# A change to a kernel

A Trainium2 kernel in raw Bass. Each change is traced through the code before it is run; then its result is given, and at the end why.

## The inputs

From the reference program:

~~~python
kernel_name = 'mk_adaln_ffn_d1_seqx_r4_bf0c65'
~~~

The reference program's inputs, by name, type and shape:

~~~text
x: float32 [32, 64, 1024]
cond_128: float32 [32, 128]
fside_S_0: float32 [64]
L0_cond_weight: float32 [64, 16, 9]
L0_cond_c_weight: float32 [64, 128]
L0_ffn_A_w: float32 [512, 1024]
L0_ffn_B_w: float32 [1024, 512]
L0_ffn_Wq_w: float32 [16, 1024]
L0_ffn_keys: float32 [64, 16]
~~~

## The kernel

This version passes the check below. Lines that stand in the diff are not repeated here, as marked.

~~~python
from contextlib import ExitStack
import concourse.bass as bass
from concourse import mybir
ALU = mybir.AluOpType
ACT = mybir.ActivationFunctionType
F32 = mybir.dt.float32
F32R = mybir.dt.float32r
P = 128
# ... lines 9 to 20 stand in the diff
JQ = J + RD
HB = JQ // 2
E = 64
RANK = 8
JC = J // P
D = 128
SMALL_CW, SMALL_C, SMALL_B, SMALL_K = 0, 64, 96, 100
SMALL = 164
def adaln_ffn(nc, x_blocks, x_rows, conv_w, a_wq, b_w, small, out):
    with ExitStack() as ctx:
        def sb(name, shape, dt=F32):
            return ctx.enter_context(nc.sbuf_tensor(name, shape, dt))
        def ps(name, shape):
            return ctx.enter_context(nc.psum_tensor(name, shape, F32))
# ... lines 35 to 49 stand in the diff
        h_lo = sb("h_lo", [P, 2, R, P], F32R)
# ... lines 51 to 57 stand in the diff
        cw = sb("cw", [P, 2 * NG, R, CI])
        u = sb("u", [P, 2 * NG, 32])
        z_g = sb("z_g", [P, 2, J])
        zt_hi = sb("zt_hi", [P, 2, JC, P], F32R)
        zt_lo = sb("zt_lo", [P, 2, JC, P], F32R)
        q_s = sb("q_s", [P, P])
        q_t = sb("q_t", [P, P])
        sc = sb("sc", [P, E])
        sc_a = sb("sc_a", [P, E])
        sc_b = sb("sc_b", [P, E])
        top_a = sb("top_a", [P, 8])
        top_b = sb("top_b", [P, 8])
        neg_max = sb("neg_max", [P, 1])
        e_all = sb("e_all", [P, E])
# ... lines 72 to 82 stand in the diff
        s_ident = sem("s_ident")
        s_w = [sem(f"s_w{k}") for k in range(2)]
        s_x0 = [sem(f"s_x0{g}") for g in range(NG)]
        s_x1 = [sem(f"s_x1{g}") for g in range(NG)]
        s_xb = [sem(f"s_xb{k}") for k in range(XB)]
        s_xn = [sem(f"s_xn{k}") for k in range(XN)]
        s_a = [sem(f"s_a{r}") for r in range(R)]
        s_b = [sem(f"s_b{c}") for c in range(JC)]
        s_small = sem("s_small")
        s_st = [sem(f"s_st{k}") for k in range(XN)]
        s_whi = sem("s_whi")
# ... lines 94 to 100 stand in the diff
        s_hhi = sem("s_hhi")
        s_hlo = sem("s_hlo")
        s_ahi = sem("s_ahi")
        s_alo = sem("s_alo")
        s_bhi = sem("s_bhi")
        s_blo = sem("s_blo")
        s_cw = sem("s_cw")
        s_up = sem("s_up")
        s_u = sem("s_u")
        s_zq = sem("s_zq")
        s_z = sem("s_z")
        s_q = sem("s_q")
        s_qz = sem("s_qz")
        s_ahd = sem("s_ahd")
        s_qtp = sem("s_qtp")
        s_qt = sem("s_qt")
        s_scp = sem("s_scp")
        s_nm = sem("s_nm")
        s_e = sem("s_e")
        s_dve = sem("s_dve")
        s_alone = sem("s_alone")
        s_zg = sem("s_zg")
        s_ztp = sem("s_ztp")
        s_zthi = sem("s_zthi")
        s_ztlo = sem("s_ztlo")
        s_out = sem("s_out")
        s_added = sem("s_added")
        block = ctx.enter_context(nc.Block())
        STEPS = 7
        A_DVE = (5, 7)
# ... lines 131 to 147 stand in the diff
            if t == NT - 1:
                return ((p_out[:, 0, :], 0, 512), (p_out[:, 1, 0:256], 512, 768), (p_z[:, 0, 0:256], 768, 1024))
            return ((p_out[:, 0, :], 0, 512), (p_out[:, 1, :], 512, 1024))
        @block.sync
        def _(sp):
            def load_blocks(t):
# ... lines 154 to 163 stand in the diff
                    sp.wait_ge(s_added, 2 * t + k + 1)
# ... lines 165 to 173 stand in the diff
            load_blocks(3)
            for c in range(JC):
# ... lines 176 to 185 stand in the diff
                    load_rows(i + 1)
            store(NT - 2)
            store(NT - 1)
            for k in range(XN):
                last = NT - XN + k
                sp.wait_ge(s_st[k], 32 * (last // XN) + 16 * len(parts(last)))
        @block.gpsimd
        def _(pool):
            nc.gpsimd.memset(ones[:], 1.0).then_inc(s_ones, 1)
            nc.gpsimd.memset(ident[:], 0.0).then_inc(s_iz, 1)
            nc.gpsimd.memset(q_s[:], 0.0).then_inc(s_qz, 1)
            pool.wait_ge(s_iz, 1)
            nc.gpsimd.affine_select(out=ident[:], in_=ident[:], compare_op=ALU.not_equal, fill=1.0, base=0,
                                    pattern=[[-1, P]], channel_multiplier=1).then_inc(s_ident, 1)
# ... lines 200 to 224 stand in the diff
                    act.wait_ge(s_u, 1)
                if t >= 2:
# ... lines 227 to 235 stand in the diff
                    act.wait_ge(s_z, t - 1)
                high(h_hi[:, t % 2], h_t[:], s_hhi)
            def split_a(r):
                act.wait_ge(s_a[r], 16)
                high(a_hi[:, r, :], a_raw[:, r, :], s_ahi)
            def split_b(c):
                act.wait_ge(s_b[c], 16)
                high(b_hi[:, c, :], b_raw[:, c, :], s_bhi)
            def split_z(t):
                act.wait_ge(s_ztp, t + 1)
                if t >= 2:
                    act.wait_ge(s_out, 2 * (t - 1))
                high(zt_hi[:, t % 2], p_t[:].rearrange("j (c t) -> j c t", c=JC), s_zthi)
            def take_q(i):
                act.wait_ge(s_zq, i + 1)
                if i == 0:
                    act.wait_ge(s_qz, 1)
                if i >= 1:
                    act.wait_ge(s_qtp, i)
# ... lines 255 to 261 stand in the diff
            act.dma_start(sm[:], small).then_inc(s_small, 16)
            split_w(0)
            split_x(0, 0)
            split_x(0, 1)
            split_x(1, 0)
            split_x(1, 1)
            add_u(0, 0)
            add_u(0, 1)
            split_x(2)
            split_h(0)
            for r in A_ACT:
                split_a(r)
            add_u(1, 0)
            add_u(1, 1)
            split_x(3)
            add_u(2, 0)
            add_u(2, 1)
            take_q(0)
            copy_q(0)
            split_h(1)
            add_u(3, 0)
            add_u(3, 1)
            exp(0)
            split_x(4)
            split_b(0)
            split_h(2)
            take_q(1)
            split_b(1)
            copy_q(1)
            split_b(2)
            split_b(3)
            take_q(2)
            exp(1)
            split_z(0)
            copy_q(2)
            for i in range(2, NT):
                if i == 2:
                    split_h(3)
                else:
# ... lines 301 to 337 stand in the diff
                        pe.wait_ge(s_hhi, t + 1)
                        if t == 1:
                            pe.wait_ge(s_hc, 2 * NG)
                        if t == 2:
                            pe.wait_ge(s_zg, 2)
                        if t >= 3:
                            pe.wait_ge(s_zg, 2 * t)
                    if k == 1 and 1 in banks:
                        pe.wait_ge(s_hlo, t + 1)
                h, a = ((h_hi, a_hi), (h_lo, a_hi), (h_hi, a_lo))[k]
                for r in chunks:
                    if t == 0 and k == 0:
                        pe.wait_ge(*a_hi_done(r))
                    if t == 0 and k == 2:
                        pe.wait_ge(s_alo, r + 1)
                    for b in banks:
                        mm = nc.tensor.matmul(z_bank(t, b)[:, 0:HB], h[:, t % 2, r, :], a[:, r, b * HB:(b + 1) * HB],
                                              start=k == 0 and r == 0, stop=k == 2 and r == R - 1)
                        if k == 2 and r == R - 1:
                            mm.then_inc(s_zq if b else s_z, 1)
            def turn_q(i):
                pe.wait_ge(s_q, i + 1)
                if i >= 1:
# ... lines 361 to 372 stand in the diff
                    mm = nc.tensor.transpose(p_t[:, c * P:(c + 1) * P], z_g[:, t % 2, c * P:(c + 1) * P], ident[:])
                mm.then_inc(s_ztp, 1)
            def out_part(t, k):
                dst, start, stop = parts(t)[k]
                cols = slice(start, stop)
                if k == 0:
                    pe.wait_ge(s_zthi, t + 1)
                    pe.wait_ge(s_ztlo, t + 1)
                if k < 2 and t >= 1:
                    pe.wait_ge(s_added, 2 * (t - 1) + k + 1)
                if t == 0:
                    pe.wait_ge(s_zg, 4)
                for c in range(JC):
                    if t == 0 and k == 0:
                        pe.wait_ge(s_bhi, c + 1)
                        pe.wait_ge(s_blo, c + 1)
                    nc.tensor.matmul(dst, zt_hi[:, t % 2, c, :], b_hi[:, c, cols], start=c == 0, stop=False)
                    nc.tensor.matmul(dst, zt_hi[:, t % 2, c, :], b_lo[:, c, cols], start=False, stop=False)
                    mm = nc.tensor.matmul(dst, zt_lo[:, t % 2, c, :], b_hi[:, c, cols], start=False, stop=c == JC - 1)
# ... lines 392 to 412 stand in the diff
            z_product(2, 0, (1,), range(R))
            turn_q(1)
# ... lines 415 to 431 stand in the diff
                    z_product(i, k, (1,), range(R))
                z_product(i, 0, (0,), range(R))
                z_product(i, 1, (0,), range(R // 2))
                turn_q(i)
                z_product(i, 1, (0,), range(R // 2, R))
# ... lines 437 to 444 stand in the diff
            turn_z(NT - 1)
            out_part(NT - 2, 0)
            out_part(NT - 2, 1)
            out_part(NT - 1, 0)
            out_part(NT - 1, 1)
            out_part(NT - 1, 2)
        @block.vector
        def _(dve):
            def low(dst, src, hi, s):
# ... lines 454 to 467 stand in the diff
                nc.vector.transpose(h_rows[:, :, :, g, :],
                                    h_c[:, t % 2, g].rearrange("q n (k c) -> q n k c", c=CI)).then_inc(s_tr, 1)
            def split_h(t):
                dve.wait_ge(s_hhi, t + 1)
                low(h_lo[:, t % 2], h_t[:], h_hi[:, t % 2], s_hlo)
            def split_a(r):
                dve.wait_ge(*a_hi_done(r))
                low(a_lo[:, r, :], a_raw[:, r, :], a_hi[:, r, :], s_alo)
            def round_a(r):
                dve.wait_ge(s_a[r], 16)
                nc.vector.tensor_copy(a_hi[:, r, :], a_raw[:, r, :]).then_inc(s_ahd, 1)
            def split_b(c):
                dve.wait_ge(s_bhi, c + 1)
                low(b_lo[:, c, :], b_raw[:, c, :], b_hi[:, c, :], s_blo)
            def split_z(t):
                dve.wait_ge(s_zthi, t + 1)
# ... lines 484 to 490 stand in the diff
                step(i, n)
                dve.sem_inc(s_alone, 1)
            def choose(i):
                step_alone(i, 1)
                nc.vector.max(top_a[:], sc[:]).then_inc(s_dve, 1)
                step(i, 2)
                nc.vector.tensor_scalar(neg_max[:], top_a[:, 0:1], -1.0, None, ALU.mult).then_inc(s_nm, 1)
                nc.vector.match_replace(sc_a[:], top_a[:], sc[:], TAKEN).then_inc(s_dve, 1)
                step_alone(i, 3)
                nc.vector.max(top_b[:], sc_a[:]).then_inc(s_dve, 1)
                step_alone(i, 4)
                nc.vector.match_replace(sc_b[:], top_b[:], sc_a[:], TAKEN).then_inc(s_dve, 1)
            def weigh(i):
                step(i, 5)
                dve.wait_ge(s_e, i + 1)
                nc.vector.scalar_tensor_tensor(out=e_top[:], in0=sc_b[:], scalar=TAKEN, in1=e_all[:],
                                               op0=ALU.is_equal, op1=ALU.mult, accum_out=e_sum[:]).then_inc(s_dve, 1)
                step(i, 6)
                nc.vector.reciprocal(e_inv[:], e_sum[:]).then_inc(s_dve, 1)
            def gate(i):
                step(i, 7)
                if i >= 2:
                    dve.wait_ge(s_ztp, i - 1)
                dve.wait_ge(s_z, i + 1)
                for k, lo, hi in ((1, HB, J), (0, 0, HB)):
                    es = slice(lo // RANK, hi // RANK)
                    nc.vector.scalar_tensor_tensor(
                        out=z_g[:, i % 2, lo:hi].rearrange("t (e k) -> t e k", k=RANK),
                        in0=z_bank(i, k)[:, 0:hi - lo].rearrange("t (e k) -> t e k", k=RANK), scalar=e_inv[:, 0:1],
                        in1=e_top[:, es].unsqueeze(2).to_broadcast([P, es.stop - es.start, RANK]),
                        op0=ALU.mult, op1=ALU.mult).then_inc(s_zg, 1)
            def add(t, k):
                src, lo, hi = parts(t)[k]
                dve.wait_ge(s_out, 2 * t + k + 1)
                if k == 0:
                    dve.wait_ge(s_xn[t % XN], 16 * (t // XN + 1))
                nc.vector.scalar_tensor_tensor(out=x_nat[:, t % XN, lo:hi], in0=src, scalar=SCALING,
                                               in1=x_nat[:, t % XN, lo:hi], op0=ALU.mult, op1=ALU.add).then_inc(s_added, 1)
            split_x(0, 0)
            split_w(0)
            split_x(0, 1)
            dve.wait_ge(s_up, 1)
            nc.vector.tensor_tensor(u[:], p_t[:, 0:P].rearrange("c (g n) -> c g n", g=2 * NG),
                                    sm[:, SMALL_B:SMALL_B + 2 * NG].unsqueeze(2).to_broadcast([P, 2 * NG, 32]),
                                    ALU.add).then_inc(s_u, 1)
            split_x(1, 0)
            split_x(1, 1)
            turn_h(0, 0)
            turn_h(0, 1)
            split_x(2)
            split_h(0)
            split_a(0)
            round_a(5)
            split_a(1)
            round_a(7)
            for r in range(2, R):
                split_a(r)
            split_x(3)
            turn_h(1, 0)
            turn_h(1, 1)
            split_h(1)
            copy_scores(0)
            choose(0)
            turn_h(2, 0)
            turn_h(2, 1)
# ... lines 556 to 591 stand in the diff
            add(NT - 2, 1)
            add(NT - 1, 0)
            add(NT - 1, 1)
            add(NT - 1, 2)
def laid_out(x, cond, bias, conv_w, cond_w, A_w, B_w, Wq_w, keys):
# ... lines 597 to 603 stand in the diff
    for s in range(2):
        for p in range(R):
            for r in range(R):
                k = R * s + p - r
                if 0 <= k <= 8:
# ... lines 609 to 615 stand in the diff
    small[:, SMALL_CW:SMALL_CW + 64] = cond_w.T
    small[:, SMALL_C:SMALL_C + 32] = cond.T
    small[:, SMALL_B:SMALL_B + 2 * NG] = np.tile(bias.reshape(2 * NG, CI).T, (R, 1))
    small[0:RD, SMALL_K:SMALL_K + E] = keys.T
    return {"x_blocks": x_blocks, "x_rows": x_rows, "conv_w": w, "a_wq": a, "b_w": b, "small": small}
_INS = ["x", "cond_128", "fside_S_0", "L0_cond_weight", "L0_cond_c_weight", "L0_ffn_A_w", "L0_ffn_B_w",
        "L0_ffn_Wq_w", "L0_ffn_keys"]
def kernel(**inputs):
    import numpy as np
    import concourse.bacc as bacc
    from concourse.bass_utils import run_bass_kernel_spmd
    nc = bacc.Bacc("TRN2", target_bir_lowering=False, num_devices=1)
    arrays, args = {}, []
    for name, a in laid_out(*(np.asarray(inputs[n]) for n in _INS)).items():
        a = np.ascontiguousarray(a)
        arrays[f"in_{name}"] = a
        args.append(nc.dram_tensor(f"in_{name}", a.shape, mybir.dt.from_np(a.dtype), kind="ExternalInput").ap())
    args.append(nc.dram_tensor("out_dram", (NT, P, L), F32, kind="ExternalOutput").ap())
    adaln_ffn(nc, *args)
    r = run_bass_kernel_spmd(nc, [arrays], core_ids=[0])
    rows = r.results[0]["out_dram"].reshape(2, 8, NN, 32, L)
    return np.ascontiguousarray(rows.transpose(1, 2, 0, 3, 4).reshape(32, 64, L))
~~~

## The check

Each version is built for the chip and then run in the instruction-level simulator with its race detector on. The run must end, and the outputs must be finite and agree with the reference within bounds. A version can fail by a data race, a semaphore race, a deadlock, NaN or inf, wrong values, a read of memory that it has not written, or a refusal by the build. The simulator fills memory that was never written with NaN and refuses most reads of bytes that still belong to an earlier tile.

## Change 1, to the kernel above

~~~diff
--- before.py
+++ after.py
@@ -9,12 +9,14 @@
 TAKEN = -float(2**127)
 SCALING = 2.0
 NT = 16
+TW = 5
 NN = 4
 NG = 2
 CI = 16
 R = 8
 LB = 128
 NM = LB + 1
+LK = LB // 2
 L = 1024
 J = 512
 RD = 16
@@ -35,15 +37,22 @@
         def sem(name):
             return ctx.enter_context(nc.semaphore(name))
         XB, XN = 3, 4
+        XE, XO = NG * NN * (LK + 1), NG * NN * LK
+        XS, XG = XE + XO, NN * NM
         ident = sb("ident", [P, P])
         ones = sb("ones", [P, P])
-        x_blk = sb("x_blk", [P, XB, NG, NN, NM])
-        x_hi = sb("x_hi", [P, 2, NG, NN, NM], F32R)
-        x_lo = sb("x_lo", [P, 2, NG, NN, NM], F32R)
+        x_blk = sb("x_blk", [P, XB, XS + 2 * XO])
+        x_hi = sb("x_hi", [P, 2, 3 * XO], F32R)
+        x_lo = sb("x_lo", [P, 2, 3 * XO], F32R)
         x_nat = sb("x_nat", [P, XN, L])
+        b_raw = x_nat
         w_raw = sb("w_raw", [P, 2, 2, NG, P])
-        w_hi = sb("w_hi", [P, 2, 2, NG, P], F32R)
-        w_lo = sb("w_lo", [P, 2, 2, NG, P], F32R)
+        w_hi = sb("w_hi", [P, 2, NG, P], F32R)
+        w_lo = sb("w_lo", [P, 2, NG, P], F32R)
+        ws_raw = sb("ws_raw", [P, 2, NG, P])
+        ws_hi = sb("ws_hi", [P, NG, P], F32R)
+        ws_lo = sb("ws_lo", [P, NG, P], F32R)
+        conv_s = sb("conv_s", [P, NG, NN, LK])
         h_c = sb("h_c", [P, 2, NG, NN, LB])
         h_t = sb("h_t", [P, R, P])
         h_hi = sb("h_hi", [P, 2, R, P], F32R)
@@ -51,7 +60,6 @@
         a_raw = sb("a_raw", [P, R, JQ])
         a_hi = sb("a_hi", [P, R, JQ], F32R)
         a_lo = sb("a_lo", [P, R, JQ], F32R)
-        b_raw = sb("b_raw", [P, JC, L])
         b_hi = sb("b_hi", [P, JC, L], F32R)
         b_lo = sb("b_lo", [P, JC, L], F32R)
         sm = sb("sm", [P, SMALL])
@@ -72,11 +80,10 @@
         e_top = sb("e_top", [P, E])
         e_sum = sb("e_sum", [P, 1])
         e_inv = sb("e_inv", [P, 1])
-        p_conv = ps("p_conv", [P, NG, 512])
+        p_conv = ps("p_conv", [P, NG + 1, 512])
         p_z = ps("p_z", [P, 2, 512])
         p_out = ps("p_out", [P, 2, 512])
         p_t = ps("p_t", [P, 512])
-        p_q = ps("p_q", [P, 512])
         QT, SC = slice(0, P), slice(P, P + E)
         s_ones = sem("s_ones")
         s_iz = sem("s_iz")
@@ -94,7 +101,13 @@
         s_wlo = sem("s_wlo")
         s_xhi = sem("s_xhi")
         s_xlo = sem("s_xlo")
-        s_xlp = sem("s_xlp")
+        s_xd = sem("s_xd")
+        s_ws = sem("s_ws")
+        s_wshi = sem("s_wshi")
+        s_wslo = sem("s_wslo")
+        s_cs = sem("s_cs")
+        s_cu = sem("s_cu")
+        s_hw = sem("s_hw")
         s_conv = sem("s_conv")
         s_hc = sem("s_hc")
         s_tr = sem("s_tr")
@@ -131,17 +144,23 @@
         A_ACT = tuple(r for r in range(R) if r not in A_DVE)
         def a_hi_done(r):
             return (s_ahd, A_DVE.index(r) + 1) if r in A_DVE else (s_ahi, A_ACT.index(r) + 1)
-        def x_pieces(t):
-            return [slice(g, g + 1) for g in range(NG)] if t < 2 else [slice(0, NG)]
         def x_split_count(t):
             return NG * (t + 1) if t < 2 else t + 3
-        X_POOL = 4
         def x_lo_done(t, g=NG - 1):
-            if t == X_POOL:
-                return s_xlp, 1
-            return s_xlo, x_split_count(t) + (g + 1 - NG if t < 2 else 0) - (t > X_POOL)
-        def conv_bank(t, g):
-            return p_out[:, g, :] if t == 1 else p_conv[:, g, :]
+            return s_xlo, x_split_count(t) + (g + 1 - NG if t < 2 else 0)
+        def x_part(x, t, k):
+            if t < 2:
+                return x[:, k * XG:(k + 1) * XG]
+            return x[:, 0:XS] if t < TW else x[:, 0:3 * XO]
+        def x_raw(t, k):
+            return x_part(x_blk[:, t % XB] if t < TW else x_blk[:, t % XB, XE:], t, k)
+        def rows_done(t, g):
+            return (s_hc, NG * t + g + 1) if t < TW else (s_hw, NG * (t - TW) + g + 1)
+        def conv_rows(t, g):
+            if t == 0 and g == 0:
+                return p_conv[:, 0:2, 0:256]
+            bank = p_conv[:, NG if t == 0 else g, :] if t != 1 else p_out[:, g, :]
+            return bank.rearrange("q (ab nk) -> q ab nk", ab=2)
         def z_bank(t, k):
             return (p_out if t == 1 else p_z)[:, k, :]
         def parts(t):
@@ -154,10 +173,12 @@
                 if t >= XB:
                     sp.wait_ge(s_xhi, x_split_count(t - XB))
                     sp.wait_ge(*x_lo_done(t - XB))
-                sp.dma_start(x_blk[:, t % XB], x_blocks[t]).then_inc(s_xb[t % XB], 16)
+                sp.dma_start(x_blk[:, t % XB, 0:XS], x_blocks[t]).then_inc(s_xb[t % XB], 16)
             def load_rows(t):
                 if t >= XN:
                     sp.wait_ge(s_st[t % XN], 32 * (t // XN))
+                else:
+                    sp.wait_ge(s_blo, t + 1)
                 sp.dma_start(x_nat[:, t % XN, :], x_rows[t]).then_inc(s_xn[t % XN], 16)
             def store(t):
                 for k, (_, lo, hi) in enumerate(parts(t)):
@@ -165,9 +186,9 @@
                     sp.dma_start(out[t][:, lo:hi], x_nat[:, t % XN, lo:hi]).then_inc(s_st[t % XN], 16)
             sp.dma_start(w_raw[:, 0], conv_w[:, 0]).then_inc(s_w[0], 16)
             for g in range(NG):
-                sp.dma_start(x_blk[:, 0, g], x_blocks[0][:, g]).then_inc(s_x0[g], 16)
+                sp.dma_start(x_part(x_blk[:, 0], 0, g), x_part(x_blocks[0], 0, g)).then_inc(s_x0[g], 16)
             for g in range(NG):
-                sp.dma_start(x_blk[:, 1, g], x_blocks[1][:, g]).then_inc(s_x1[g], 16)
+                sp.dma_start(x_part(x_blk[:, 1], 1, g), x_part(x_blocks[1], 1, g)).then_inc(s_x1[g], 16)
             load_blocks(2)
             for r in range(R):
                 sp.dma_start(a_raw[:, r, :], a_wq[:, r]).then_inc(s_a[r], 16)
@@ -176,10 +197,11 @@
                 sp.dma_start(b_raw[:, c, :], b_w[:, c]).then_inc(s_b[c], 16)
             load_blocks(4)
             sp.dma_start(w_raw[:, 1], conv_w[:, 1]).then_inc(s_w[1], 16)
+            load_blocks(5)
             for t in range(XN):
                 load_rows(t)
             for i in range(2, NT):
-                if i + 3 < NT:
+                if 2 < i and i + 3 < NT:
                     load_blocks(i + 3)
                 store(i - 2)
                 if 1 <= i - 2 and i + 1 < NT:
@@ -200,25 +222,29 @@
             pool.wait_ge(s_small, 16)
             nc.gpsimd.tensor_copy(cw[:], sm[:, SMALL_CW:SMALL_CW + 64].rearrange("d (g c) -> d g c", c=CI).unsqueeze(2)
                                   .to_broadcast([P, 2 * NG, R, CI])).then_inc(s_cw, 1)
-            t = X_POOL
-            pool.wait_ge(s_xhi, x_split_count(t))
-            nc.gpsimd.tensor_tensor(x_lo[:, t % 2], x_blk[:, t % XB], x_hi[:, t % 2].bitcast(F32),
-                                    ALU.subtract).then_inc(s_xlp, 1)
         @block.scalar
         def _(act):
             def high(dst, src, s):
                 nc.scalar.activation(dst, src, ACT.Copy).then_inc(s, 1)
             def split_w(pair):
                 act.wait_ge(s_w[pair], 16)
-                high(w_hi[:, pair], w_raw[:, pair], s_whi)
+                if pair == 1:
+                    act.wait_ge(s_conv, NG * 8)
+                high(w_hi[:], w_raw[:, pair], s_whi)
             def split_x(t, k=0):
                 if t >= 2:
                     act.wait_ge(s_conv, NG * (t - 1))
                     act.wait_ge(s_xb[t % XB], 16 * (t // XB + (t % XB == 2)))
                 else:
                     act.wait_ge((s_x0, s_x1)[t][k], 16)
-                at = x_pieces(t)[k]
-                high(x_hi[:, t % 2, at], x_blk[:, t % XB, at], s_xhi)
+                if t >= TW:
+                    act.wait_ge(s_xd, t - TW + 1)
+                high(x_part(x_hi[:, t % 2], t, k), x_raw(t, k), s_xhi)
+            def sum_w(pair):
+                act.wait_ge(s_ws, pair + 1)
+                if pair == 1:
+                    act.wait_ge(s_conv, NG * 8)
+                high(ws_hi[:], ws_raw[:, pair], s_wshi)
             def add_u(t, g):
                 act.wait_ge(s_conv, NG * t + g + 1)
                 if t == 0:
@@ -227,9 +253,20 @@
                     act.wait_ge(s_tr, NG * (t - 2) + g + 1)
                 for n in range(NN):
                     at = t % 8 * NN + n
-                    last = nc.scalar.activation(h_c[:, t % 2, g, n, :], conv_bank(t, g)[:, n * LB:(n + 1) * LB], ACT.Identity,
-                                                bias=u[:, t // 8 * NG + g, at:at + 1])
+                    last = nc.scalar.activation(h_c[:, t % 2, g, n, :].rearrange("q (ab k) -> q ab k", ab=2),
+                                                conv_rows(t, g)[:, :, n * LK:(n + 1) * LK],
+                                                ACT.Identity, bias=u[:, t // 8 * NG + g, at:at + 1])
                 last.then_inc(s_hc, 1)
+            def add_u_shared(t):
+                act.wait_ge(s_cs, t - TW + 1)
+                if t > TW:
+                    act.wait_ge(s_hw, NG * (t - TW))
+                for g in range(NG):
+                    for n in range(NN):
+                        at = t % 8 * NN + n
+                        last = nc.scalar.activation(conv_s[:, g, n, :], p_conv[:, NG, (g * NN + n) * LK:(g * NN + n + 1) * LK],
+                                                    ACT.Identity, bias=u[:, t // 8 * NG + g, at:at + 1])
+                    last.then_inc(s_cu, 1)
             def split_h(t):
                 act.wait_ge(s_tr, NG * (t + 1))
                 if t >= 2:
@@ -255,7 +292,7 @@
                 nc.scalar.activation(q_s[:, 0:RD], z_bank(i, 1)[:, J - HB:HB], ACT.Copy).then_inc(s_q, 1)
             def copy_q(i):
                 act.wait_ge(s_qtp, i + 1)
-                nc.scalar.activation(q_t[:], p_q[:, QT], ACT.Copy).then_inc(s_qt, 1)
+                nc.scalar.activation(q_t[:], p_t[:, QT], ACT.Copy).then_inc(s_qt, 1)
             def exp(i):
                 act.wait_ge(s_nm, i + 1)
                 nc.scalar.activation(e_all[:], sc[:], ACT.Exp, bias=neg_max[:]).then_inc(s_e, 1)
@@ -301,37 +338,100 @@
                     take_q(i)
                     copy_q(i)
                 exp(i)
-                if i + 2 < NT:
+                if i + 2 < TW:
                     add_u(i + 2, 0)
                     add_u(i + 2, 1)
+                elif i + 2 < NT:
+                    add_u_shared(i + 2)
                 split_z(i - 1)
                 if i + 2 < NT:
                     split_h(i + 2)
-                if i == 4:
+                if i == 2:
+                    sum_w(0)
+                if i == 5:
                     split_w(1)
+                    sum_w(1)
                 if i + 3 < NT:
                     split_x(i + 3)
             split_z(NT - 1)
         @block.tensor
         def _(pe):
-            def conv(t, g):
+            def direct(t, g, ab, k, first, last):
+                w, x = ((w_hi, x_hi), (w_hi, x_lo), (w_lo, x_hi))[k]
+                blocks = x[:, t % 2, g * XG:(g + 1) * XG]
+                even = blocks[:, 0:NN * (LK + 1)].rearrange("p (n k) -> p n k", n=NN)
+                odd = blocks[:, NN * (LK + 1):].rearrange("p (n k) -> p n k", n=NN)
+                for s, half in enumerate((odd, even[:, :, 1:LK + 1]) if ab else (even[:, :, 0:LK], odd)):
+                    mm = nc.tensor.matmul(conv_rows(t, g)[:, ab, :], w[:, s, g, :], half,
+                                          start=first and s == 0, stop=last and s == 1)
+                return mm
+            def conv_direct(t, g):
+                pe.wait_ge(s_xhi, x_split_count(t) + (g - 1 if t < 2 else 0))
+                if t >= 3:
+                    pe.wait_ge(*rows_done(t - 1, g))
+                for ab in range(2):
+                    direct(t, g, ab, 0, True, False)
+                    direct(t, g, ab, 2, False, False)
+                    pe.wait_ge(*x_lo_done(t, g))
+                    mm = direct(t, g, ab, 1, False, True)
+                mm.then_inc(s_conv, 1)
+            def conv_first():
+                pe.wait_ge(s_whi, 1)
+                pe.wait_ge(s_xhi, 1)
+                for ab in range(2):
+                    direct(0, 0, ab, 0, True, False)
+                pe.wait_ge(s_xlo, 1)
+                for ab in range(2):
+                    direct(0, 0, ab, 1, False, False)
+                pe.wait_ge(s_wlo, 1)
+                for ab in range(2):
+                    mm = direct(0, 0, ab, 2, False, True)
+                mm.then_inc(s_conv, 1)
+                conv_direct(0, 1)
+            def conv_third():
+                pe.wait_ge(s_xhi, x_split_count(2))
+                pe.wait_ge(*rows_done(0, 0))
+                for ab in range(2):
+                    for k, last in ((0, False), (2, False), (1, True)):
+                        if k == 1:
+                            pe.wait_ge(*x_lo_done(2))
+                        for g in range(NG):
+                            mm = direct(2, g, ab, k, k == 0, last)
+                            if last and ab == 1:
+                                mm.then_inc(s_conv, 1)
+            def conv_products(t, g, dst, ws, part):
+                for k, (w, x) in enumerate(((ws[0], x_hi), (ws[1], x_hi), (ws[0], x_lo))):
+                    if x is x_lo:
+                        pe.wait_ge(*x_lo_done(t))
+                    at = (part * NG + g) * 256
+                    mm = nc.tensor.matmul(dst, w, x[:, t % 2, at:at + 256], start=k == 0, stop=k == 2)
+                return mm
+            def conv_shared(t):
                 pair = t // 8
-                bank = conv_bank(t, g)
-                if t % 8 == 0 and g == 0:
+                if t == TW or t == 8:
+                    pe.wait_ge(s_wshi, pair + 1)
+                    pe.wait_ge(s_wslo, pair + 1)
                     pe.wait_ge(s_whi, pair + 1)
-                pe.wait_ge(s_xhi, x_split_count(t) + (g - 1 if t < 2 else 0))
-                if t >= 2:
-                    pe.wait_ge(s_hc, NG * (t - 2 if t == 2 else t - 1) + g + 1)
-                for k, (w, x) in enumerate(((w_hi, x_hi), (w_hi, x_lo), (w_lo, x_hi)) if t < 3 else
-                                           ((w_hi, x_hi), (w_lo, x_hi), (w_hi, x_lo))):
-                    if x is x_lo:
-                        pe.wait_ge(*x_lo_done(t, g))
-                    if w is w_lo and t % 8 == 0 and g == 0:
-                        pe.wait_ge(s_wlo, pair + 1)
-                    for s in range(2):
-                        mm = nc.tensor.matmul(bank, w[:, pair, s, g, :], x[:, t % 2, g, :, s:s + LB],
-                                              start=k == 0 and s == 0, stop=k == 2 and s == 1)
-                mm.then_inc(s_conv, 1)
+                    pe.wait_ge(s_wlo, pair + 1)
+                pe.wait_ge(s_xhi, x_split_count(t))
+                if t > TW:
+                    pe.wait_ge(s_cu, NG * (t - TW))
+                for g in range(NG):
+                    mm = conv_products(t, g, p_conv[:, NG, g * 256:(g + 1) * 256],
+                                       (ws_hi[:, g, :], ws_lo[:, g, :]), 0)
+                mm.then_inc(s_cs, 1)
+                for g in range(NG):
+                    pe.wait_ge(*rows_done(t - 1, g))
+                    for ab in range(2):
+                        mm = conv_products(t, g, p_conv[:, g, ab * 256:(ab + 1) * 256],
+                                           (w_hi[:, ab, g, :], w_lo[:, ab, g, :]), 1 + ab)
+                    mm.then_inc(s_conv, 1)
+            def conv(t):
+                if t >= TW:
+                    conv_shared(t)
+                else:
+                    for g in range(NG):
+                        conv_direct(t, g)
             def z_product(t, k, banks, chunks):
                 if chunks[0] == 0:
                     if k == 0 and 1 in banks:
@@ -361,12 +461,16 @@
                     pe.wait_ge(s_dve, STEPS * (i - 1) + 1)
                 else:
                     pe.wait_ge(s_ident, 1)
-                nc.tensor.transpose(p_q[:, QT], q_s[:], ident[:]).then_inc(s_qtp, 1)
+                    pe.wait_ge(s_u, 1)
+                if i >= 3:
+                    pe.wait_ge(s_ztlo, i - 1)
+                nc.tensor.transpose(p_t[:, QT], q_s[:], ident[:]).then_inc(s_qtp, 1)
             def scores(i):
                 pe.wait_ge(s_qt, i + 1)
-                nc.tensor.matmul(p_q[:, SC], q_t[:], sm[:, SMALL_K:SMALL_K + E], start=True, stop=True).then_inc(s_scp, 1)
+                nc.tensor.matmul(p_t[:, SC], q_t[:], sm[:, SMALL_K:SMALL_K + E], start=True, stop=True).then_inc(s_scp, 1)
             def turn_z(t):
                 pe.wait_ge(s_zg, 2 * (t + 1))
+                pe.wait_ge(s_dve, STEPS * (min(t + 1, NT - 1) if t else 2) + 1)
                 if t >= 1:
                     pe.wait_ge(s_ztlo, t)
                 for c in range(JC):
@@ -392,21 +496,21 @@
                 mm.then_inc(s_out, 1)
             pe.wait_ge(s_ones, 1)
             for _ in range(8):
-                nc.tensor.matmul(p_q[:, 0:P], ones[:], ones[:], start=True, stop=True)
+                nc.tensor.matmul(p_t[:, 0:P], ones[:], ones[:], start=True, stop=True)
             pe.wait_ge(s_cw, 1)
             for g in range(2 * NG):
                 mm = nc.tensor.matmul(p_t[:, g * 32:(g + 1) * 32],
                                       cw[:, g].rearrange("d r c -> d (r c)"),
                                       sm[:, SMALL_C:SMALL_C + 32], start=True, stop=True)
             mm.then_inc(s_up, 1)
-            for t in range(3):
-                for g in range(NG):
-                    conv(t, g)
+            conv_first()
+            conv(1)
+            conv_third()
             for k in range(3):
                 z_product(0, k, (1, 0), range(R))
-            conv(3, 0)
+            conv_direct(3, 0)
             turn_q(0)
-            conv(3, 1)
+            conv_direct(3, 1)
             scores(0)
             for k in range(3):
                 z_product(1, k, (1, 0), range(R))
@@ -415,17 +519,17 @@
             z_product(2, 1, (1,), range(R))
             scores(1)
             z_product(2, 2, (1,), range(R))
-            turn_z(0)
             z_product(2, 0, (0,), range(R))
             z_product(2, 1, (0,), range(R // 2))
             turn_q(2)
             z_product(2, 1, (0,), range(R // 2, R))
             z_product(2, 2, (0,), range(R))
             scores(2)
-            for g in range(NG):
-                conv(4, g)
+            conv_direct(4, 0)
+            turn_z(0)
+            conv_direct(4, 1)
+            out_part(0, 0)
             turn_z(1)
-            out_part(0, 0)
             out_part(0, 1)
             for i in range(3, NT):
                 for k in range(3):
@@ -437,8 +541,7 @@
                 z_product(i, 2, (0,), range(R))
                 scores(i)
                 if i + 2 < NT:
-                    for g in range(NG):
-                        conv(i + 2, g)
+                    conv(i + 2)
                 turn_z(i - 1)
                 out_part(i - 2, 0)
                 out_part(i - 2, 1)
@@ -454,14 +557,35 @@
                 nc.vector.tensor_tensor(dst, src, hi.bitcast(F32), ALU.subtract).then_inc(s, 1)
             def split_w(pair):
                 dve.wait_ge(s_whi, pair + 1)
-                low(w_lo[:, pair], w_raw[:, pair], w_hi[:, pair], s_wlo)
+                low(w_lo[:], w_raw[:, pair], w_hi[:], s_wlo)
             def split_x(t, k=0):
                 dve.wait_ge(s_xhi, x_split_count(t) + (k - 1 if t < 2 else 0))
-                at = x_pieces(t)[k]
-                low(x_lo[:, t % 2, at], x_blk[:, t % XB, at], x_hi[:, t % 2, at], s_xlo)
+                low(x_part(x_lo[:, t % 2], t, k), x_raw(t, k), x_part(x_hi[:, t % 2], t, k), s_xlo)
+            def sum_w(pair):
+                nc.vector.tensor_tensor(ws_raw[:, pair], w_raw[:, pair, 0], w_raw[:, pair, 1], ALU.add).then_inc(s_ws, 1)
+            def split_ws(pair):
+                dve.wait_ge(s_wshi, pair + 1)
+                low(ws_lo[:], ws_raw[:, pair], ws_hi[:], s_wslo)
+            def differ(t):
+                dve.wait_ge(s_xb[t % XB], 16 * (t // XB + (t % XB == 2)))
+                blocks = x_blk[:, t % XB]
+                even = blocks[:, 0:XE].rearrange("p (n k) -> p n k", k=LK + 1)
+                odd = blocks[:, XE:XS].rearrange("p (n k) -> p n k", k=LK)
+                for ab in range(2):
+                    last = nc.vector.tensor_tensor(blocks[:, XS + ab * XO:XS + (ab + 1) * XO].rearrange("p (n k) -> p n k", k=LK),
+                                                   even[:, :, ab:ab + LK], odd, ALU.subtract)
+                last.then_inc(s_xd, 1)
+            def add_shared(t, g):
+                dve.wait_ge(s_conv, NG * t + g + 1)
+                dve.wait_ge(s_cu, NG * (t - TW) + g + 1)
+                dve.wait_ge(s_tr, NG * (t - 2) + g + 1)
+                nc.vector.tensor_tensor(h_c[:, t % 2, g].rearrange("q n (ab k) -> q ab n k", ab=2),
+                                        p_conv[:, g].rearrange("q (ab n k) -> q ab n k", ab=2, n=NN),
+                                        conv_s[:, g].unsqueeze(1).to_broadcast([P, 2, NN, LK]),
+                                        ALU.add).then_inc(s_hw, 1)
             def turn_h(t, g):
                 h_rows = h_t[:].rearrange("l k (n g c) -> l n k g c", n=NN, g=NG)
-                dve.wait_ge(s_hc, NG * t + g + 1)
+                dve.wait_ge(*rows_done(t, g))
                 if t >= 1 and g == 0:
                     dve.wait_ge(s_hhi, t)
                     dve.wait_ge(s_hlo, t)
@@ -484,7 +608,7 @@
                 low(zt_lo[:, t % 2], p_t[:].rearrange("j (c t) -> j c t", c=JC), zt_hi[:, t % 2], s_ztlo)
             def copy_scores(i):
                 dve.wait_ge(s_scp, i + 1)
-                nc.vector.tensor_copy(sc[:], p_q[:, SC]).then_inc(s_dve, 1)
+                nc.vector.tensor_copy(sc[:], p_t[:, SC]).then_inc(s_dve, 1)
             def step(i, n):
                 dve.wait_ge(s_dve, STEPS * i + n)
             def step_alone(i, n):
@@ -556,36 +680,50 @@
             weigh(0)
             gate(0)
             split_h(2)
+            split_x(4)
             split_b(0)
             copy_scores(1)
             choose(1)
             weigh(1)
             gate(1)
-            split_z(0)
             split_b(1)
             turn_h(3, 0)
             turn_h(3, 1)
             split_b(2)
             split_b(3)
+            copy_scores(2)
+            split_z(0)
             for i in range(2, NT):
-                copy_scores(i)
+                if i > 2:
+                    copy_scores(i)
                 choose(i)
                 if i == 2:
                     split_h(3)
+                if TW <= i + 3 < NT:
+                    if i == 2:
+                        sum_w(0)
+                    differ(i + 3)
                 weigh(i)
-                if i + 2 < NT:
-                    turn_h(i + 2, 0)
                 gate(i)
-                if i + 2 < NT:
-                    turn_h(i + 2, 1)
+                for g in range(NG):
+                    if i + 2 < NT:
+                        if i + 2 >= TW:
+                            add_shared(i + 2, g)
+                        turn_h(i + 2, g)
                 split_z(i - 1)
                 if i + 2 < NT:
                     split_h(i + 2)
+                if i == 2:
+                    split_ws(0)
+                if i + 3 < NT:
+                    split_x(i + 3)
                 add(i - 2, 0)
                 if i == 4:
+                    dve.wait_ge(s_w[1], 16)
+                    sum_w(1)
+                if i == 5:
                     split_w(1)
-                if i + 3 < NT:
-                    split_x(i + 3)
+                    split_ws(1)
                 add(i - 2, 1)
             split_z(NT - 1)
             add(NT - 2, 0)
@@ -597,7 +735,11 @@
     import numpy as np
     padded = np.zeros((32, 64, R * NM), np.float32)
     padded[:, :, 4:4 + L] = x
-    x_blocks = padded.reshape(8, NN, 2, NG, CI, NM, R).transpose(2, 0, 4, 6, 3, 1, 5).reshape(NT, P, NG, NN, NM)
+    blocks = padded.reshape(8, NN, 2, NG, CI, NM, R).transpose(2, 0, 4, 6, 3, 1, 5).reshape(NT, P, NG, NN, NM)
+    even, odd = blocks[..., 0::2], blocks[..., 1::2]
+    by_group = np.concatenate([even.reshape(NT, P, NG, -1), odd.reshape(NT, P, NG, -1)], axis=3).reshape(NT, P, -1)
+    by_kind = np.concatenate([even.reshape(NT, P, -1), odd.reshape(NT, P, -1)], axis=2)
+    x_blocks = np.concatenate([by_group[:TW], by_kind[TW:]], axis=0)
     x_rows = x.reshape(8, NN, 2, 32, L).transpose(2, 0, 1, 3, 4).reshape(NT, P, L)
     w = np.zeros((CI, R, 2, 2, NG, 4, 2, CI), np.float32)
     taps = conv_w.reshape(2, NG, CI, CI, 9)
@@ -609,7 +751,7 @@
                     w[:, p, :, s, :, r % 4, r // 4, :] = taps[..., k].transpose(3, 0, 1, 2)
     w = w.reshape(P, 2, 2, NG, P)
     def chunked(m):
-        return m.reshape(-1, 4, 32, 2, 4).transpose(4, 2, 1, 3, 0).reshape(P, R, -1)
+        return m.reshape(-1, 2, 32, 2, 2, 4).transpose(5, 2, 3, 1, 4, 0).reshape(P, R, -1)
     a = np.concatenate([chunked(A_w), chunked(Wq_w)], axis=2)
     b = B_w.T.reshape(JC, P, L).transpose(1, 0, 2)
     small = np.zeros((P, SMALL), np.float32)
~~~

### Trace

1. Inventory of the diff, in order.
- Constants: `TW = 5`, `LK = 64`; then `XE = 520`, `XO = 512`, `XS = 1032`, `XG = 516`.
- Buffers: `x_blk` is 3 slots of 2056; `x_hi`/`x_lo` are 2 of 1536; `b_raw` aliases `x_nat`; `w_hi`/`w_lo` hold one pair; `ws_*` and `conv_s` are new.
- PSUM: `p_conv` gains a bank and `p_q` goes; its users move to `p_t`.
- Semaphores: `s_xlp` goes; `s_xd, s_ws, s_wshi, s_wslo, s_cs, s_cu, s_hw` arrive.
- Helpers: `x_part`, `x_raw`, `rows_done`, `conv_rows`.
- SP: `load_blocks(5)` earlier; `load_rows` waits on `s_blo` for t < 4.
- Pool: the subtract goes.
- Act: `sum_w`, `add_u_shared`, new waits in `split_w`/`split_x`, `copy_q` reads `p_t`.
- PE: direct and shared convolutions, new waits in `turn_q` and `turn_z`, and `turn_z(0)` moves behind `scores(2)`.
- DVE: `differ`, `add_shared`, `split_ws`, and `split_z(0)` moves behind `copy_scores(2)`.
- Host: even/odd layouts and a new `chunked` order.

2. Space. PSUM: 3 + 2 + 2 + 1 = 8 banks. SBUF per partition: ident and ones 1024; x_blk 24672; x_hi and x_lo 24576; x_nat 16384; w_raw 4096; w_hi and w_lo 4096; ws 4096; conv_s 2048; h_c 8192; h_t 4096; h_hi and h_lo 16384; the three a 50688; b_hi and b_lo 32768; sm 656; cw 2048; u 512; z_g 4096; zt 8192; q_s and q_t 1024; five [P,64] 1280; the rest 76. The sum is 211004 bytes. The Trainium skill's SBUF page leaves about 208 KiB, so it fits by about 1,800, enough for a few small paddings.

3. Arithmetic. With E and O the even and odd blocks, row 2k is w0·E[k] + w1·O[k]. The shared form is (w0+w1)·O[k] + w0·(E[k]−O[k]), which is equal. Row 2k+1 is (w0+w1)·O[k] + w1·(E[k+1]−O[k]) = w0·O[k] + w1·E[k+1], also right. `at = (part * NG + g) * 256` picks odd, diff0, diff1 from the 1536 elements of `x_blk[..., XE:]`. The row order in `h_c` is ab·64 + k. With m = 64a + 2b + ab, a 32-row block is numbered 2·ab + a, and the transpose `(5, 2, 3, 1, 4, 0)` places ab before a. The host order agrees.

4. Do accumulation groups clear each other? In `conv_first`, ab 0 and ab 1 of (0,0) are interleaved, but `p_conv[:, 0:2, 0:256]` puts them in banks 0 and 1. Tile (0,1) uses bank 2. `conv_third` interleaves g (separate banks) and finishes ab 0 before ab 1. `conv_direct` finishes one ab before the next start. No open group meets another start in its bank.

5. Bank reuse. `conv_third` writes banks 0 and 1 after `rows_done(0, 0)`, s_hc ≥ 1, which covers both halves of tile (0,0). `conv_direct(3, g)` waits for s_hc ≥ 5 + g. Tile 1 lies in `p_out`, and z(1) waits for s_hc ≥ 4.

6. Does the `b_raw` alias race with the row loads? `load_rows(t)` waits for `s_blo` ≥ t + 1. That low part waited for `s_bhi` ≥ t + 1, so both readers of row t are finished.

7. `x_blk` reuse. `load_blocks(5)` waits for s_xhi ≥ 5 and s_xlo ≥ 5, tile 2 done. `differ(5)` waits for s_xb[2] ≥ 32. For tile 8 the load waits for tile 5's high and low parts, whose reads also cover the difference area. `split_x(4)` on Act needs s_conv ≥ 6 and s_xb[1] ≥ 16, both available early. DVE then splits tile 4, giving s_xlo = 7 = `x_split_count(4)`.

8. Now the merged bank `p_t`, taken user by user. The u product is read before `turn_q(0)`, which waits for `s_u` ≥ 1. `scores(0)` waits for `s_qt` ≥ 1. `turn_q(1)` waits for s_dve ≥ 1, `copy_scores(0)`. `turn_q(2)` waits for s_dve ≥ 8, `copy_scores(1)`. With `turn_z(0)` later, nothing else holds the bank. These accesses are ordered.

9. Does the move of `turn_z(0)` agree with each queue? PE now runs `turn_q(2)`, z products of tile 2, `scores(2)`, `conv_direct(4, 0)`, `turn_z(0)`. `scores(2)` begins with `pe.wait_ge(s_qt, i + 1)`, s_qt ≥ 3. `s_qt` is incremented only in `copy_q`, once per call, so the third increment is `copy_q(2)`.

10. Act's order stands in the printed kernel: `take_q(2)`, `exp(1)`, `split_z(0)`, `copy_q(2)`, then the loop. Could a hunk change it? The hunks around it are `-255,7 +292,7` and `-301,37 +338,100`. Both start with offset 37, and the lines between number 262 to 300 and all stand printed. So `split_z(0)` still precedes `copy_q(2)`.

11. `split_z(0)` starts with `act.wait_ge(s_ztp, t + 1)`, s_ztp ≥ 1. The only increment is `mm.then_inc(s_ztp, 1)` in `turn_z`, and the first such call is `turn_z(0)`.
- Act holds at s_ztp ≥ 1; `copy_q(2)` is behind it.
- PE holds at s_qt ≥ 3 with s_qt = 2; `turn_z(0)` is behind it.
- A wait blocks its own instruction stream, so neither moves.

12. Is there a way out by another engine? DVE reaches `copy_scores(2)`, which waits for s_scp ≥ 3, given by `scores(2)`; it stops too. `turn_z(0)` itself also asks for s_dve ≥ 15, that same copy, so it depends on `scores(2)` twice over. SP waits in `store(0)` for s_added. The old order had `turn_z(0)` in front of `scores(2)`, which is what let Act through.

13. Does execution get that far? `take_q(2)` needs s_zq ≥ 3 and s_qtp ≥ 2: the bank-1 products of z(2) come before `scores(2)`. `exp(1)` needs `choose(1)`, which needs `scores(1)`, satisfied by `copy_q(1)`. Nothing printed stops the run earlier.

14. Remaining places. `split_w(1)` overwrites `w_hi` after s_conv ≥ 16, tile 7 done; `conv_shared(8)` waits for `s_whi` ≥ 2. DVE's low part is ordered through `s_whi`. `add_shared` waits for s_conv, s_cu and s_tr before reading bank g and writing `h_c`. Its inputs are one PSUM and one SBUF tensor, a legal mix.

15. Weighing. The space, sums and banks hold in the checked places. The cycle `scores(2)` → `copy_q(2)` → `split_z(0)` → `turn_z(0)` → `scores(2)` is fixed by program order on two queues and met on every schedule, at tile 2. The forecast is a deadlock.

Verdict before the run: it deadlocks (chance of passing: 2 in 100).

### Result

The version deadlocked.

~~~text
DeadlockException: Deadlock detected!
simulate(): machine quiescent with 13 timeline(s) still parked — deadlock:
  Core 0: ACT waits for PE, PE waits for ACT.
  Core 0: ACT is stuck at I-336 (Activation, kernel.py:228): s_ztp (Sem169) is 0 and must be >= 1. PE I-1030 (Matmult, kernel.py:477) would add 1, but comes 18 instructions after I-1008, where PE is stuck; 15 more instructions would add to it.
  Core 0: PE is stuck at I-1008 (Matmult, kernel.py:470): s_qt (Sem162) is 2 and must be >= 3. ACT I-338 (Activation, kernel.py:295) would add 1, but comes 1 instruction after I-336, where ACT is stuck; 13 more instructions would add to it.
  Core 0: PL is stuck at I-3512 (EventSemaphore, just after kernel.py:223): barrier_Pool_Activation_PE_DVE_SP_gather (Sem96) is 0 and must be >= 4. ACT I-3503 (Drain, just after kernel.py:228) would add 1, but comes 246 instructions after I-336, where ACT is stuck; 3 more instructions would add to it.
  Core 0: SP is stuck at I-89 (DMACopy, kernel.py:186): s_added (Sem173) is 0 and m
~~~

## Trying a fix

Step 11 found this cycle: ACT's I-336 is `split_z(0)`, with `s_ztp` 0 of 1; PE's I-1008 is `scores(2)`, with `s_qt` 2 of 3. The repair must put `copy_q(2)` ahead of `split_z(0)`, matching PE's new order.

~~~diff
--- before.py
+++ after.py
@@ -330,6 +330,6 @@
             take_q(2)
             exp(1)
+            copy_q(2)
             split_z(0)
-            copy_q(2)
             for i in range(2, NT):
                 if i == 2:
~~~

`copy_q(2)` needs `s_qtp` at 3 from `turn_q(2)`, which precedes `scores(2)`. It raises `s_qt` to 3; `copy_scores(2)` then gives `s_dve` 15 and releases `turn_z(0)`. Later iterations already keep this order. No count or byte changes. The remaining risk is a second fault behind this one, in the shared convolutions or the second weight pair, which the stopped run never reached; their printed waits appear consistent. Chance of passing: 87 in 100.

The patched version passed the check.

The run confirms that `copy_q(2)` before `split_z(0)` cures the cycle and that tiles 3 to 15 finish; the patched version was not run on a chip. The swap adds no wait and gives up no part of the change. Moving PE's `turn_z(0)` back before `scores(2)` would undo a line of the change and would still block on `s_dve` ≥ 15, which `copy_scores(2)` gives.

## Why change 1 failed

The rule is that a wait holds everything behind it in its own stream; the printed order decides the case. Before the change, `turn_z(0)` stood ahead of `scores(2)` and `p_q` kept the scores out of `p_t`. The Trainium skill's TensorE page calls ScalarE strict FIFO and lets TensorE pull only LDWEIGHTS ahead, with matmuls in program order, so a chip would hang as well (not run).

The trace in hindsight. The trace's forecast of a deadlock was right. Steps 9 to 11 decided it and hold: PE's order, Act's order and the single sources of `s_qt` and `s_ztp`. The recount gives 211004 bytes with about 1,800 spare, and s_xlo = 7 after tile 4. Step 12 placed SP in `store(0)`, whose wait `sp.wait_ge(s_added, 2 * t + k + 1)` is printed in the kernel; the message shows that semaphore at 0. DVE's halt at `copy_scores(2)` follows from the code, but the printed part of the message does not reach it. The failing run alone says nothing of the later tiles in step 14; the patched version, which differs only in Act's order, covers them in the simulator.

To carry over. When a producer call is moved later in one engine's stream, as `turn_z(0)` was past `scores(2)`, list what the calls it now follows wait for, and check that no engine waits for the moved producer ahead of an increment that those waits need.
